# A change to a kernel

A Trainium2 kernel in raw Bass. Each change is traced through the code before it is run; then its result is given, and at the end why.

## The inputs

From the reference program:

~~~python
kernel_name = 'mk_adaln_ffn_d1_seqx_r4_e95f4a'
_drawn_inputs = setup_inputs
def setup_inputs(seed: int=0):
    np.random.seed(seed)
    _w = jnp.asarray
    def _rec_inputs():
        import jax
        import jax.numpy as jnp
        _rk = jax.random.key(seed)
        x = -7.109e-05 + 0.9999 * jax.random.normal(jax.random.fold_in(_rk, 1), (64, 64, 1024), jnp.float32)
        _lenS = 64 - jax.random.randint(jax.random.fold_in(_rk, 7), (64,), 0, max(1, 64 // 4) + 1, jnp.int32)
        _lenS2 = 64 - jax.random.randint(jax.random.fold_in(_rk, 8), (64,), 0, max(1, 64 // 4) + 1, jnp.int32)
        itok_B_0_15 = jax.random.randint(jax.random.fold_in(_rk, 11), (64,), 0, 16, jnp.int32)
        return (x, itok_B_0_15)
    x, itok_B_0_15 = _rec_inputs()
    def _L0_cond_setup():
        import jax, jax.numpy as jnp
        import numpy as np
        B, C, T = (64, 64, 1024)
        S, D = (16, 64)
        key = jax.random.key(seed)
        k1, k2, k3 = jax.random.split(key, 3)
        x = jax.random.normal(k1, (B, C, T), dtype=jnp.float32)
        condition = jax.random.randint(k2, (B,), 0, S, dtype=jnp.int64)
        bound = float(np.sqrt(6.0 / C))
        weights = jax.random.uniform(k3, (S, C, D), dtype=jnp.float32, minval=-bound, maxval=bound)
        return {'x': x, 'condition': condition, 'weights': weights}
    _L0_cond_all = _L0_cond_setup()
    _L0_cond_in = {k: v for k, v in _L0_cond_all.items() if k in ('weights',)}
    del _L0_cond_all
    def _L0_ffn_setup():
        import jax, jax.numpy as jnp
        import numpy as np
        BATCH, SEQ, D = (2, 512, 1024)
        K, TOPK, RANK = (64, 16, 16)
        ALPHA = 32.0
        SCALING = ALPHA / RANK
        key = jax.random.key(seed)
        k1, k2, k3, k4 = jax.random.split(key, 4)
        x = jax.random.normal(k1, (BATCH, SEQ, D), dtype=jnp.float32)
        A = jax.random.normal(k2, (K, RANK, D), dtype=jnp.float32) * 0.02
        B = jax.random.normal(k3, (K, D, RANK), dtype=jnp.float32) * 0.02
        Wr = jax.random.normal(k4, (K, D), dtype=jnp.float32) * 0.02
        return {'x': x, 'A': A, 'B': B, 'Wr': Wr}
    _L0_ffn_all = _L0_ffn_setup()
    _L0_ffn_in = {k: v for k, v in _L0_ffn_all.items() if k in ('A', 'B', 'Wr')}
    del _L0_ffn_all
    return {'x': x, 'itok_B_0_15': itok_B_0_15, 'L0_cond_weights': _L0_cond_in['weights'], 'L0_ffn_A': _L0_ffn_in['A'], 'L0_ffn_B': _L0_ffn_in['B'], 'L0_ffn_Wr': _L0_ffn_in['Wr']}
def setup_inputs(seed=0):
    import zlib
    import numpy as np
    out = dict(_drawn_inputs(seed))
    spreads = {}
    factors = {}
    for name, (base, spread) in spreads.items():
        noise = np.random.default_rng([zlib.crc32(name.encode()), seed]).standard_normal(out[name].shape)
        drawn = base * np.exp(spread * noise) if base else spread * noise
        out[name] = jnp.asarray(drawn.astype(out[name].dtype))
    for name, factor in factors.items():
        out[name] = (out[name] * factor).astype(out[name].dtype)
    return out
~~~

## The kernel

This version passes the check below. Parts that the changes do not touch are left out, as marked.

~~~python
from collections import deque
from contextlib import ExitStack
import concourse.bass as bass
from concourse import mybir
F32 = mybir.dt.float32
F32R = mybir.dt.float32r
I32 = mybir.dt.int32
ALU = mybir.AluOpType
AXIS = mybir.AxisListType
ACT = mybir.ActivationFunctionType
NS = 4
NW = 9
NO = 8
UNITS = 56
WARM = 11
SPREAD = [1, 3, 4, 7, 16, 18, 20, 22]
SENT = -3.4028234663852886e38
TWO = [(), (4, 6), (4, 6), (4, 6)]
LEVEL = (4, 6)
USED = [[*range(28)] + [n for m in range(7) for n in (
    range(56 + 7 * LEVEL.index(m), 63 + 7 * LEVEL.index(m)) if m in TWO[s] else range(28 + 4 * m, 32 + 4 * m))]
    for s in range(NS)]
BASE = [sum(len(u) for u in USED[:s]) for s in range(NS + 1)]
FIRST = ["P2", "P1", "P5", "P3", "P6", "P7", "P4"]
SECOND = ["Q2", "Q1", "Q6", "Q7", "Q4", "Q5", "Q3"]
USES1 = ["y21", "y11", "T1", "y22", "T2", "T3", "T4"]
USES2 = ["G12", "G11", "S2", "S3", "G22", "S1", "S4"]
CHAIN = {"P5", "P3", "P7", "P4", "Q6", "Q7", "Q4", "Q3"}
INTO = {"Q2": (4, 0), "Q1": (4, 0), "Q6": (4, 1), "Q7": (0, 1), "Q4": (0, 0), "Q5": (0, 1), "Q3": (4, 1)}
FORMS = ["b11", "b21", "t2", "t1", "t3", "b22", "t4"]
# ... lines 31 to 33 left out
MADE = [0, 6, 1, 4, 2, 3, 5]
MADE_AT = {4: [16, 17, 20, 21, 22, 23, 24], 6: [0, 2, 4, 6, 12, 13, 15]}
HEAD = [(0, 0, 0), (0, 0, 1), (1, 0, 0), (1, 0, 1), (2, 0, 0), (0, 1, 0), (1, 1, 0), (2, 0, 1), (3, 0, 0), (2, 1, 0),
# ... lines 37 to 40 left out
EARLY, LATE = ((0, 1), (2,), (3,), ()), ((), (0,), (1,), (2, 3))
NONE = ((), (), (), ())
def steps(s, m):
    return 7 if m in TWO[s] else 4
def cond_step(s, m, i):
    step = 4 * m + i
    if s + 1 == NS or i > 3:
        return None
    if s == 0:
        return SPREAD.index(step) if step in SPREAD else None
    return step // 3 if step in range(2, 24, 3) else None
def splits_first(s, m, j):
# ... lines 53 to 66 left out
def splits_second(s, m, c):
    if m == 3 and 4 in TWO[s]:
        return [("G22", k) for k in ((0, 1), (2,), (3,), (4,))[c]]
    if m == 4 and 4 in TWO[s]:
        return [("G22", c + 5)] if c < 2 else [("S1", c - 2)] if c < 6 else []
    if m == 5 and 6 in TWO[s]:
        return [("S4", k) for k in ((0,), (1, 2), (3,), (4,))[c]]
    if m == 6 and 6 in TWO[s]:
        return [("S4", c + 5)] if c < 2 else [("y21", c - 2)] if c < 6 and s + 1 < NS else []
    if m < 6:
        return [(USES2[m + 1], c)]
    return [("y21", c)] if s + 1 < NS else []
def places():
    spare = deque([*range(NO), NO + 4, NO + 5])
    at, before, holder, nth = {}, {}, {}, {}
    def take(name, s, c):
        k = spare.popleft()
        at[name, s, c], before[name, s, c], holder[k] = k, holder.get(k), (name, s, c)
        nth[name, s, c] = len(nth) + 1
    def give(name, s):
        spare.extend(at[name, s, c] for c in range(4))
    for c in range(4):
        take("y21", 0, c)
    for s in range(NS):
        for m in range(7):
            for j in range(4):
                if s == 0 and m >= 5:
                    for k in (NO + 4, NO + 5):
                        if k in spare:
                            spare.remove(k)
# ... lines 97 to 110 left out
        if s == 0:
            spare.extend(range(NO, NO + 4))
    last = {k: [key for key, place in at.items() if place == k and key[1] == 0][-1] for k in (NO + 4, NO + 5)}
    return at, before, nth, last
AT, BEFORE, NTH, LAST_XO = places()
def tile_done(s, m, j):
    return 49 * s + 7 * m + (j + 1 if j < 3 else 7)
def chunk_done(s, m, c):
    return 49 * s + 7 * m + 4 + c
def chunk_done2(s, m, c):
    return 7 * sum(k not in TWO[r] for r in range(s + 1) for k in range(7 if r < s else m)) + 4 + c
def tile_done2(s, m, i):
    return chunk_done2(s, m, 0) - 4 + (i + 1 if i < 3 else 7)
def form_done(s, m, k):
    return 7 * level_before(s, m) + k + 1
def level_before(s, m):
    return sum(len(TWO[r]) for r in range(s)) + TWO[s].index(m)
def split_done(name, s, c):
    m = USES2.index(name) if name in USES2 else 0
    return sum(steps(r, m) for r in range(s)) + c + 1
def outs():
    order = []
    for s in range(NS):
        for m in range(7):
            if m in TWO[s]:
                order += [(s, m, 0, 0), (s, m - 1, 3, 1), *((s, m, i, 0) for i in range(1, 7))]
            elif m + 1 in TWO[s]:
                order += [(s, m, i, r) for i, r in ((0, 0), (1, 0), (0, 1), (1, 1), (2, 0), (3, 0), (2, 1))]
            else:
                order += [(s, m, i, 0) for i in range(4)]
    return {key: n + 1 for n, key in enumerate(order)}
OUTS = outs()
def out_done(s, m, i, r=0):
    return OUTS[s, m, i, r]
def unit_use(n):
    s = max(s for s in range(NS) if BASE[s] <= n)
    return s, USED[s][n - BASE[s]]
def rows_number(s, i, a):
    if s:
        return 16 * s + 2 * i + 2 - a
    return 5 + COND0_ORDER.index((i, a))
def rows_all(s, r, a):
    return 4 if (s, r, a) == (0, 0, 1) else rows_number(s, 4 * r + 3, a)
def f(t):
    return t.bitcast(F32)
def adaln_ffn(nc, x, cond, wts, A, B, Wr, ident, out):
    Wd = nc.dram_tensor("Wd", (UNITS + 14, 128, 1024), F32, kind="Internal").ap()
    xf = x.rearrange("b c t -> (b c) t")
    of = out.rearrange("b c t -> (b c) t")
    with ExitStack() as ctx:
        def sb(name, shape, dt):
            return ctx.enter_context(nc.sbuf_tensor(name, shape, dt))
        def pb(name, shape):
            return ctx.enter_context(nc.psum_tensor(name, shape, F32))
        def sem(name):
            return ctx.enter_context(nc.semaphore(name))
        R = sb("R", [128, 2, 8, 512], F32)
        Cq = sb("Cq", [128, 4, 4, 512], F32)
        Op = sb("Op", [128, NO, 2, 512], F32R)
        Wt = sb("Wt", [128, NW, 2, 512], F32R)
        Q = sb("Q", [128, 8, 1024], F32)
        u = sb("u", [128, 4, 512], F32)
        with nc.sbuf_tensor("BR", [128, 3, 4, 512], F32) as BR:
# ... lines 174 to 176 left out
        with nc.sbuf_tensor("xc", [128, 2, 1024], F32) as xc:
# ... lines 178 to 181 left out
        SG = sb("SG", [128, 2, 512], F32)
        sS = sb("sS", [128, 512], F32)
        G = sb("G", [128, 4, 2, 64], F32)
# ... lines 185 to 195 left out
        S = pb("S", [128, 512])
        T = pb("T", [128, 4, 128])
        p_first, p_second, p_cond, p_two = sem("p_first"), sem("p_second"), sem("p_cond"), sem("p_two")
        p_score, p_sturn, p_gturn = sem("p_score"), sem("p_sturn"), sem("p_gturn")
        a_hi, a_whi, a_rows = sem("a_hi"), sem("a_whi"), sem("a_rows")
        a_prod = {name: sem(f"a_{name}") for name in ("P2", "P1", "P5", "P3")}
        a_s, a_sc, a_exp, a_sg, a_wr = sem("a_s"), sem("a_sc"), sem("a_exp"), sem("a_sg"), sem("a_wr")
        v_lo = {name: sem(f"v_lo_{name}") for name in [*USES1, "y12", *USES2]}
        v_wlo = sem("v_wlo")
        v_prod = {name: sem(f"v_{name}") for name in ("P1", "P6", "P7", "P4")}
        v_t1, v_t2, v_t3, v_t4 = sem("v_t1"), sem("v_t2"), sem("v_t3"), sem("v_t4")
        v_asum = sem("v_asum")
        v_bsum = {name: sem(f"v_{name}") for name in ("T1b", "T2b", "T3b", "T4b")}
        v_gate = [sem(f"v_gate{q}") for q in range(4)]
        v_s1, v_s2, v_s3, v_s4 = sem("v_s1"), sem("v_s2"), sem("v_s3"), sem("v_s4")
        v_two = sem("v_two")
        v_wsum, v_made, a_made = sem("v_wsum"), sem("v_made"), sem("a_made")
        v_out, v_top, v_wbd, v_wr = sem("v_out"), sem("v_top"), sem("v_wbd"), sem("v_wr")
        g_zero = sem("g_zero")
        l_cn, l_id, l_wr = sem("l_cn"), sem("l_id"), sem("l_wr")
        l_x0 = [[sem(f"l_x0{i}{a}") for a in range(2)] for i in range(8)]
        l_x1 = [sem(f"l_x1{n}") for n in range(4)]
        l_an = [[sem(f"l_an{i}{t}") for t in range(2 if i < 4 else 1)] for i in range(8)]
        l_b = [sem(f"l_b{i}") for i in range(4)]
        l_xc = [sem(f"l_xc{i}") for i in range(2)]
        l_w = [sem(f"l_w{i}") for i in range(8)]
        l_q = [sem(f"l_q{i}") for i in range(8)]
        o_q = [sem(f"o_q{i}") for i in range(8)]
        l_t = [sem(f"l_t{i}") for i in range(NW)]
        o_t = [sem(f"o_t{i}") for i in range(NW)]
        o_two = [sem("o_two0"), sem("o_two1")]
        o_made = [sem(f"o_made{i}") for i in range(4)]
        block = ctx.enter_context(nc.Block())
        raws = [BR[:, 0], BR[:, 1], BR[:, 2], u]
        x0 = [raws[i // 2][:, 2 * (i % 2):2 * (i % 2) + 2, :].rearrange("p a b -> p (a b)") for i in range(8)]
        Wa = xc[:, 0, :].rearrange("p (v d) -> p v d", d=64)
        Sw = SG[:, 0, :].rearrange("p (c k) -> p c k", k=64)
        banks = [Cb[:, 0, :], Cb[:, 1, :], S[:, :], T[:, :, :].rearrange("p a n -> p (a n)")]
        def y(k, lo, hi):
            return R[:, k // 2, 4 * (k % 2) + lo:4 * (k % 2) + hi, :]
        def s2_place(s, c):
            return u[:, c, :] if s else R[:, 1, 4 + c, :]
        def part(key, a):
            k = AT[key]
            if key[0] in USES2 and USES2.index(key[0]) in TWO[key[1]]:
                return (Op[:, k, a, :] if k < NO else Ox[:, k - NO, a, :]).rearrange("p (c n) -> p c n", n=256)
            return Op[:, k, a, :] if k < NO else Ox[:, k - NO, a, :] if k < NO + 4 else Xo[:, k - NO - 4, a, :]
        def quarter(block, name):
            c, n = {"b11": (0, 0), "b12": (0, 1), "b21": (1, 0), "b22": (1, 1), "t1": (0, 1), "t2": (0, 0),
                    "t3": (1, 1), "t4": (1, 0)}[name]
            return block[:, 2 * c:2 * c + 2, 256 * n:256 * n + 256]
        def weight2(m, k):
            c, n = [(0, 0), (1, 0), (1, 1), (0, 0), (0, 1), (1, 0), (1, 1)][k]
            return (u if m == 4 else raws[2])[:, 2 * c:2 * c + 2, 256 * n:256 * n + 256]
        def made(m, n):
            if m == 4:
                return raws[1 - n % 4 // 2][:, 2 * (n % 2):2 * (n % 2) + 2, :].rearrange("p a n -> p (a n)")
            return xc[:, n % 2, :]
        def made_before(m):
            return 7 * LEVEL.index(m)
        def stored(m, n):
            return (o_made[n % 4], 16 * (n // 4 + 1)) if m == 4 else (o_made[n % 2], 16 * (n // 2 + 3))
        def made_part(m, n, a):
            return made(m, n)[:, 512 * a:512 * a + 512].rearrange("p (c n) -> p c n", n=256)
        def out2(m, r):
            (tile, half), (t, n) = INTO[SECOND[m]], INTO2[r]
            at = 512 * half + 256 * t
            return Q[:, tile + 2 * n:tile + 2 * n + 2, at:at + 256]
        def places2(m):
            return (Cq[:, 1, :, :], Cq[:, 3, :, :]) if m == 4 else (Cq[:, 2, :, :], u[:, :, :])
        def source(name, s, c):
            if s == 0 and name == "y21":
                return banks[c]
            if name == "S2":
                return s2_place(s, c)
            if name in USES2 and USES2.index(name) in TWO[s]:
                return quarter(places2(USES2.index(name))[FORMS[c][0] == "t"], FORMS[c])
            if name in ("G12", "G22", "G11", "S1", "S3", "S4"):
                return Cq[:, {"G12": 2, "G22": 1, "G11": 3, "S1": 0, "S3": 3, "S4": 2}[name], c, :]
            k = {"y11": 0, "T1": 0, "T2": 0, "y21": 1, "T4": 1, "y12": 2, "T3": 2, "y22": 3}[name]
            return y(k, c, c + 1)[:, 0, :]
        def unit_source(n):
            m, j = n // 4, n % 4
            if m < 7:
                return (Q[:, j, 512:1024], Q[:, j, 0:512], Cq[:, 2, j, :], Q[:, j, 512:1024], Q[:, j, 0:512],
                        Q[:, j + 4, 0:512], Q[:, j + 4, 512:1024])[m]
            return (u[:, j, :], BR[:, 0, j, :], BR[:, 0, j, :], BR[:, 1, j, :], u[:, j, :], BR[:, 0, j, :],
                    BR[:, 2, j, :])[m - 7]
        def w_landed(n):
            return 16 * len([i for i in range(UNITS, n + 1) if i % NW == n % NW])
        def w_used(n):
            s, i = unit_use(n)
            if i >= UNITS:
                return p_two, form_done(s, LEVEL[(i - UNITS) // 7], (i - UNITS) % 7)
            m, j = i // 4, i % 4
            return (p_first, tile_done(s, m, j)) if m < 7 else (p_second, chunk_done2(s, m - 7, j))
        def operand_used(name, s, c):
            if name == "y12":
                return p_score, 7 * s + 4 + c
            if name in USES1:
                return p_first, chunk_done(s, USES1.index(name), c)
            if USES2.index(name) in TWO[s]:
                return p_two, form_done(s, USES2.index(name), c)
            return p_second, chunk_done2(s, USES2.index(name), c)
        def bank_read(s, m, j, second):
            if second and m or not second and not m:
                s, m, second = (s, m - 1, True) if second else (s - 1, 6, True)
            else:
                m, second = (6, False) if second else (m - 1, False)
            if second and m in TWO[s]:
                return v_out, (out_done(s, m, 1), out_done(s, m, 6), out_done(s, m, 5), out_done(s, m - 1, 3, 1))[j]
            if second:
                return v_out, out_done(s, m, j)
            return (v_prod if FIRST[m] in v_prod else a_prod)[FIRST[m]], 4 * s + j + 1
        def an_landed(i, a):
            return (l_an[i][0], 16) if i >= 4 else (l_an[i][a], 32 if (i, a) == (0, 1) else 16)
        def x0_load(e, i, a):
            e.dma_start(x0[i][:, 512 * a:512 * a + 512], xf[128 * i:128 * i + 128, 512 * a:512 * a + 512]
                        ).then_inc(l_x0[i][a], 16)
        def x1_load(e, n):
            lo, b = 2 * (n % 2), n // 2
            e.dma_start(raws[lo // 2].rearrange("p (i a) n -> p i a n", a=2)[:, 0:2, 1, 256 * b:256 * b + 256],
                        xf[128 * lo:128 * lo + 256, 512 + 256 * b:768 + 256 * b].rearrange("(i p) n -> p i n", p=128)
                        ).then_inc(l_x1[n], 16)
        def an_load(e, i, a, n=1):
            e.dma_start(Q[:, i, 512 * a:512 * (a + n)], A[i, :, 512 * a:512 * (a + n)]).then_inc(l_an[i][a], 16)
        @block.sync
        def _(e):
            which_regs = [e.alloc_register(f"w{b}") for b in range(8)]
            loaded = [UNITS]
            def weights_load(used):
                while loaded[0] < BASE[NS] and loaded[0] - NW < used:
                    n = loaded[0]
                    k, had = n % NW, n - NW
                    e.wait_ge(*w_used(had))
                    if had < UNITS:
                        e.wait_ge(o_t[k], 16 * (had // NW + 1))
                    i = unit_use(n)[1]
                    if n < BASE[2] and i < UNITS:
                        e.wait_ge(o_t[i % NW], 16 * (i // NW + 1))
                    elif n < BASE[2]:
                        m, at = LEVEL[(i - UNITS) // 7], MADE.index((i - UNITS) % 7)
                        e.wait_ge(*stored(m, at))
                    e.dma_start(f(Wt[:, k, :, :]).rearrange("p a b -> p (a b)"), Wd[i]).then_inc(l_t[k], 16)
                    loaded[0] += 1
            def unit_store(n):
                e.wait_ge(v_wlo, n + 1)
                e.dma_start(Wd[n], f(Wt[:, n % NW, :, :]).rearrange("p a b -> p (a b)")).then_inc(o_t[n % NW], 16)
            def made_store(m, n):
                e.wait_ge(v_made, made_before(m) + n + 1)
                e.dma_start(Wd[UNITS + 7 * LEVEL.index(m) + MADE[n]], made(m, n)).then_inc(o_made[n % 4 if m == 4 else n % 2], 16)
            def cond_weights(s, half):
                e.load(which_regs, cnd[0:1, 16 * s + 8 * half:16 * s + 8 * half + 8])
                which = [e.snap(r, min_val=0, max_val=15) for r in which_regs]
                for b in range(8):
                    i, h = 4 * half + b // 2, b % 2
                    e.wait_ge(p_cond, rows_number(s - 1, i, 0 if s > 1 or i < 4 else 1))
                    e.dma_start(wbd[64 * h:64 * h + 64, i, 64 * h:64 * h + 64],
                                wts[64 * h:64 * h + 64, bass.ds(which[b], 1), :].rearrange("c a d -> c (a d)")
                                ).then_inc(l_w[i], 16)
            def x_load(s, i):
                k, n = i % 2, 8 * s + i
                if i >= 2:
                    e.wait_ge(p_cond, rows_number(s, i - 2, 0))
                elif s > 1:
                    e.wait_ge(p_cond, rows_number(s - 1, 6 + i, 0))
                    if s == 2:
                        e.wait_ge(*stored(6, 6 - i))
                else:
                    e.wait_ge(*operand_used(*LAST_XO[NO + 4 + k]))
                e.dma_start(xc[:, k, :], xf[128 * n:128 * n + 128, :]).then_inc(l_xc[k], 16)
            def q_load(s, i):
                n = 8 * s + i
                e.dma_start(Q[:, i, :], xf[128 * n:128 * n + 128, :]).then_inc(l_q[i], 16)
            def q_store(s, i, lo, hi):
                n = 8 * s + i
                e.dma_start(of[128 * n:128 * n + 128, lo:hi], Q[:, i, lo:hi]).then_inc(o_q[i], 16)
            e.dma_start(cnd[:, :], cond.rearrange("(a b) -> a b", a=1)).then_inc(l_cn, 16)
            x1_load(e, 0)
            x1_load(e, 2)
            e.dma_start(Q[0:64, 0, 512:1024], A[0, 0:64, 512:1024]).then_inc(l_an[0][1], 16)
            an_load(e, 1, 1)
            x0_load(e, 1, 0)
            e.dma_start(SG[:, 0, :], Wr).then_inc(l_wr, 16)
            x0_load(e, 3, 0)
            an_load(e, 4, 0, 2)
            x0_load(e, 4, 0)
            x0_load(e, 5, 0)
            an_load(e, 6, 0, 2)
            x0_load(e, 6, 0)
            x0_load(e, 7, 0)
            an_load(e, 3, 0)
            an_load(e, 7, 0, 2)
            e.dma_start(idn[:, :], ident[:, :]).then_inc(l_id, 16)
            for i in range(4, 8):
                x0_load(e, i, 1)
            for n in range(4):
                unit_store(n)
            e.wait_ge(l_cn, 16)
            e.wait_ge(g_zero, 2)
            for s in range(NS):
                more = s + 1 < NS
                for m in range(7):
                    for j in range(4):
                        step = 4 * m + j
                        weights_load(BASE[s] + step)
                        if s == 1 and step - 1 in MADE_AT[6]:
                            made_store(6, MADE_AT[6].index(step - 1))
                        if s == 0 and 6 <= step < 10:
                            q = 9 - step
                            e.wait_ge(a_rows, max(rows_all(0, q // 2, 0), rows_all(0, q // 2, 1)))
                            e.dma_start(raws[q].rearrange("p a b -> p (a b)"),
                                        B[(1, 1, 0, 0)[q], (0, 1, 1, 0)[q]]).then_inc(l_b[q], 16)
                        if s and 8 <= step < 16:
                            if step < 12:
                                e.wait_ge(o_q[step - 8], 16 * s)
# ... lines 412 to 417 left out
                        if s == 0 and 16 <= step < 20:
                            e.wait_ge(v_wlo, 17 + j)
                            q_load(0, j)
                        if s == 0 and 24 <= step < 28:
                            e.wait_ge(v_wlo, 25 + j)
                            q_load(0, 4 + j)
                        if more and step in (16, 20):
# ... lines 425 to 429 left out
                for m, name in enumerate(SECOND):
                    for i in range(steps(s, m)):
                        step = 4 * m + i
                        weights_load(BASE[s] + USED[s].index(UNITS + 7 * LEVEL.index(m) + i if m in TWO[s] else 28 + 4 * m))
                        if s == 0 and step - 1 in MADE_AT[4]:
                            made_store(4, MADE_AT[4].index(step - 1))
                        if s == 0 and m < 6:
                            unit_store(32 + step)
# ... lines 438 to 441 left out
                        if s and i == 2 and m < 6 and m not in TWO[s]:
                            weights_load(BASE[s] + USED[s].index(28 + 4 * m) + 4)
                        if m == 6 and m in TWO[s]:
                            if i in (1, 5, 6):
# ... lines 446 to 458 left out
        def _(e):
            e.memset(sS[:, :], 0.0).then_inc(g_zero, 1)
            e.memset(wbd[:, :, :], 0.0).then_inc(g_zero, 1)
        @block.tensor
        def _(e):
            def cond_half(s, src, i, a):
                v = rows_number(s, i, a)
                b = (v + 1) % 2
                e.wait_ge(a_rows, v - 2 if v > 6 else v - 4)
                for c in range(4):
                    t = e.matmul(Cb[:, b, 128 * c:128 * c + 128], src[:, 512 * a + 128 * c:512 * a + 128 * c + 128],
                                 wbd[:, i, :], start=True, stop=True)
                t.then_inc(p_cond, 1)
            def first(s, m, j):
                fresh = FIRST[m] not in CHAIN
# ... lines 474 to 479 left out
                else:
                    e.wait_ge(v_wlo, n + 1)
                for c in range(4):
                    if j == 0:
# ... lines 484 to 490 left out
            def head():
                for n, (c, a, z) in enumerate(HEAD):
                    if a:
                        e.wait_ge(v_wlo, 1)
                    else:
                        e.wait_ge(a_whi, 1)
# ... lines 497 to 503 left out
            def second(s, m, i):
                fresh = SECOND[m] not in CHAIN
                e.wait_ge(*bank_read(s, m, i, True))
                for c in range(4):
                    n = BASE[s] + USED[s].index(28 + 4 * m + c)
                    k = n % NW
                    if i == 0:
# ... lines 511 to 513 left out
                        else:
                            e.wait_ge(v_wlo, n + 1)
                    for a, z in ((0, 0), (0, 1), (1, 0)):
                        t = e.matmul(Pb[:, i, :], part((USES2[m], s, c), a)[:, 128 * i:128 * i + 128], Wt[:, k, z, :],
# ... lines 518 to 521 left out
            def two(s, m, k):
                n = BASE[s] + USED[s].index(UNITS + 7 * LEVEL.index(m) + k)
                at = n % NW
                e.wait_ge(v_lo[USES2[m]], split_done(USES2[m], s, k))
# ... lines 526 to 541 left out
            def score(name, s, a, begin):
                for c in range(4):
                    e.wait_ge(v_lo[name], 4 * s + c + 1)
                    for z in (1, 0):
                        t = e.matmul(S[:, :], WrT[:, 4 * a + c, :], part((name, s, c), z),
                                     start=begin and (c, z) == (0, 1), stop=not begin and (c, z) == (3, 0))
                    if name == "y12" or c == 3:
                        t.then_inc(p_score, 1)
# ... lines 550 to 552 left out
            for c in range(4):
                for i in range(4):
# ... lines 555 to 558 left out
                    t = e.matmul(banks[c][:, 128 * i:128 * i + 128], x0[i][:, 512 + 128 * c:640 + 128 * c],
                                 wbd[:, i, :], start=True, stop=True)
                t.then_inc(p_cond, 1)
            for s in range(NS):
                more = s + 1 < NS
# ... lines 564 to 578 left out
                        if (m, j) == (3, 0):
                            e.wait_ge(a_s, 2 * s + 1)
                            score("y22", s, 1, True)
                        if (m, j) == (3, 0 if s else 1):
                            score("y12", s, 0, False)
                        if (m, j) in ((1, 1), (3, 1 if s else 2)):
                            h = 2 * s + (m == 3)
                            e.wait_ge(a_s, h + 1)
                            if h:
                                e.wait_ge(a_sg, h)
                            else:
                                e.wait_ge(a_rows, 4)
                                e.wait_ge(l_id, 16)
                            for i in range(4):
                                t = e.transpose(T[:, i, :], sS[:, 128 * i:128 * i + 128], idn[:, :])
                            t.then_inc(p_sturn, 1)
                        if (m, j) in ((2, 3), (4, 3) if s else (5, 0)):
                            h = 2 * s + (m > 3)
                            e.wait_ge(v_top, 10 * h + 10)
                            for i in range(4):
                                t = e.transpose(T[:, i, :], G[:, i, :, :].rearrange("p a k -> p (a k)"), idn[:, :])
                            t.then_inc(p_gturn, 1)
                        if s == 0:
                            for i, a in COND0.get(4 * m + j, ()):
                                if i >= 4 and a == 0:
                                    e.wait_ge(v_wbd, 2 * i + 2)
                                e.wait_ge(l_x0[i][a], 16)
                                cond_half(0, x0[i], i, a)
                for m in range(7):
                    for i in range(steps(s, m)):
                        step = 4 * m + i
                        if m in TWO[s]:
                            two(s, m, i)
                        else:
                            second(s, m, i)
                        k = cond_step(s, m, i)
                        if k is not None:
                            e.wait_ge(l_w[k], 32 * (s + 1))
                            e.wait_ge(l_xc[k % 2], 16 * (4 * s + k // 2 + 1 + (k % 2 == 0)))
                            for a in (1, 0):
                                cond_half(s + 1, xc[:, k % 2, :], k, a)
        @block.scalar
        def _(e):
            def place_free(key):
                if BEFORE[key]:
                    e.wait_ge(*operand_used(*BEFORE[key]))
                elif AT[key] == NO + 4:
                    e.wait_ge(v_wbd, 16)
                elif NO <= AT[key] < NO + 4:
                    e.wait_ge(v_wlo, UNITS)
                    for n in range(3, 7):
                        e.wait_ge(*stored(4, n))
            def hi(name, s, c):
                e.copy(part((name, s, c), 0), source(name, s, c)).then_inc(a_hi, 1)
            def made_hi(m, n):
                if n >= (4 if m == 4 else 2):
                    e.wait_ge(*stored(m, n - (4 if m == 4 else 2)))
                elif m == 6:
                    e.wait_ge(p_cond, rows_number(1, 6 + n, 0))
                else:
                    e.wait_ge(v_wlo, 48 if n < 2 else 52)
                if n > 2:
                    e.wait_ge(v_wsum, 4 * LEVEL.index(m) + n - 2)
                e.copy(made_part(m, n, 0).bitcast(F32R), weight2(m, MADE[n])).then_inc(a_made, 1)
            def unit_hi(n):
                if n >= NW:
                    e.wait_ge(*w_used(n - NW))
                    e.wait_ge(o_t[n % NW], 16 * (n // NW))
                e.copy(Wt[:, n % NW, 0, :], unit_source(n)).then_inc(a_whi, 1)
            def cond_copy(s, i, a):
                v = rows_number(s, i, a)
                e.wait_ge(p_cond, v)
                if s:
                    e.wait_ge(v_lo["T4"], 4 * s)
                    if s == 1 and i >= 4:
                        e.wait_ge(v_s4, 4)
                e.copy(R[:, i // 4, 4 * a:4 * a + 4, 128 * (i % 4):128 * (i % 4) + 128],
                       Cb[:, (v + 1) % 2, :].rearrange("p (c n) -> p c n", n=128)).then_inc(a_rows, 1)
            def hi_first(name, s, c):
                place_free((name, s, c))
                if name == "y11":
                    e.wait_ge(a_rows, rows_all(s, 0, 0))
                elif name == "T1":
                    e.wait_ge(v_t1, s + 1)
                elif name == "y22":
                    e.wait_ge(a_rows, rows_all(s, 1, 1))
                elif name == "y12":
                    e.wait_ge(a_rows, rows_all(s, 1, 0))
                elif name == "T2":
                    e.wait_ge(v_t2, 4 * s + c + 1)
                elif name == "T3":
                    e.wait_ge(v_t3, s + 1)
                elif name == "T4":
                    e.wait_ge(v_t4, s + 2 if s else 1 + c // 2)
                elif name == "G12":
                    e.wait_ge(v_gate[2], 4 * s + c + 1)
                hi(name, s, c)
            def hi_second(name, s, c):
                place_free((name, s, c))
                if name == "y21":
                    e.wait_ge(a_rows, rows_all(s, 0, 1))
                elif name == "G11":
                    e.wait_ge(v_gate[3], 4 * s + c + 1)
                elif name == "S2":
                    e.wait_ge(v_s2, 4 * s + c + 1)
# ... lines 684 to 687 left out
                elif name == "G22":
                    e.wait_ge(v_two, 4 * level_before(s, 4) + SUMS2.index(FORMS[c]) + 1)
                elif name == "S1":
                    e.wait_ge(v_s1, 4 * s + c + 1)
                elif name == "S4" and (6 not in TWO[s] or FORMS[c][0] == "b"):
                    e.wait_ge(v_s4, 4 * s + 4 if s else c + 1)
                elif name == "S4":
                    e.wait_ge(v_two, 4 * level_before(s, 6) + SUMS2.index(FORMS[c]) + 1)
                hi(name, s, c)
            e.dma_start(Wa, wts).then_inc(l_xc[0], 16)
# ... lines 698 to 710 left out
            for c in range(4):
                place_free(("y21", 0, c))
                e.wait_ge(p_cond, c + 1)
                hi("y21", 0, c)
                if c == 1:
# ... lines 716 to 729 left out
            for s in range(NS):
                more = s + 1 < NS
                for m, name in enumerate(FIRST):
                    for j in range(4):
                        if s == 0:
# ... lines 735 to 741 left out
                            unit_hi(n)
                        for key in splits_first(s, m, j):
                            hi_first(key[0], s, key[1])
                        if s == 1 and 4 * m + j in MADE_AT[6]:
                            made_hi(6, MADE_AT[6].index(4 * m + j))
                        if (m, j) in ((1, 3), (3, 3) if s else (4, 0)):
                            h = 2 * s + (m > 1)
# ... lines 749 to 774 left out
                        if name in a_prod and (s == 0 or j % 2):
# ... lines 776 to 779 left out
                            elif name == "P3":
                                e.wait_ge(v_wlo, 9 + j)
                                e.wait_ge(v_asum, 4 * j + 3)
                            e.copy(Cq[:, {"P2": 1, "P1": 0, "P5": 3, "P3": 2}[name], j + 1 - n:j + 1, :],
# ... lines 784 to 787 left out
                for m in range(7):
                    for i in range(steps(s, m)):
# ... lines 790 to 804 left out
                        if s == 0 and step in MADE_AT[4]:
                            made_hi(4, MADE_AT[4].index(step))
                        for name, c in splits_second(s, m, i):
                            hi_second(name, s + (name == "y21"), c)
# ... lines 809 to 813 left out
        def _(e):
            def add(to, one, two, on, op=ALU.add, n=1):
                e.tensor_tensor(to, one, two, op).then_inc(on, n)
            def lo(name, s, c):
                e.wait_ge(a_hi, NTH[name, s, c])
                add(part((name, s, c), 1), source(name, s, c), f(part((name, s, c), 0)), v_lo[name], ALU.subtract)
            def made_lo(m, n):
                e.wait_ge(a_made, made_before(m) + n + 1)
                add(made_part(m, n, 1).bitcast(F32R), weight2(m, MADE[n]), made_part(m, n, 0), v_made, ALU.subtract)
                a11, a12, a21, a22 = weight2(m, 0), weight2(m, 1), weight2(m, 4), weight2(m, 6)
                if n == 1:
                    if m == 6:
                        e.wait_ge(v_wlo, UNITS)
                    add(a21, a11, a21, v_wsum, ALU.subtract)
                elif n == 2:
                    e.wait_ge(v_made, made_before(m) + 3)
                    e.wait_ge(v_wsum, 4 * LEVEL.index(m) + 1)
                    add(a22, a22, a21, v_wsum, ALU.subtract)
                    e.wait_ge(v_wsum, 4 * LEVEL.index(m) + 2)
                    add(a11, a22, a11, v_wsum)
                elif n == 3:
# ... lines 835 to 854 left out
                    add(quarter(to, "t4"), quarter(b, "b21"), quarter(to, "t2"), v_two, ALU.subtract)
            def unit_lo(n):
                e.wait_ge(a_whi, n + 1)
                add(Wt[:, n % NW, 1, :], unit_source(n), f(Wt[:, n % NW, 0, :]), v_wlo, ALU.subtract)
            def sum_t1(s):
                e.wait_ge(v_lo["y11"], 4 * s + 4)
                e.wait_ge(a_rows, rows_all(s, 1, 0))
                add(y(0, 0, 4), y(2, 0, 4), y(0, 0, 4), v_t1, ALU.subtract)
            def sum_t2(s, c):
                e.wait_ge(v_lo["T1"], 4 * s + c + 1)
                e.wait_ge(a_rows, rows_all(s, 1, 1))
                add(y(0, c, c + 1), y(3, c, c + 1), y(0, c, c + 1), v_t2, ALU.subtract)
            def sum_t3(s):
                e.wait_ge(v_lo["y12"], 4 * s + 4)
                add(y(2, 0, 4), y(3, 0, 4), y(2, 0, 4), v_t3, ALU.subtract)
            def sum_t4(s, lo, hi):
                e.wait_ge(v_t2, 4 * s + hi)
                add(y(1, lo, hi), y(1, lo, hi), y(0, lo, hi), v_t4, ALU.subtract)
            def sums_a(j):
                A11, A12, A21, S1 = Q[:, j, 0:512], Q[:, j, 512:], Q[:, j + 4, 0:512], Cq[:, 2, j, :]
                e.wait_ge(*an_landed(4 + j, 0))
                add(S1, A21, Q[:, j + 4, 512:], v_asum)
                e.wait_ge(v_asum, 4 * j + 1)
                e.wait_ge(*an_landed(j, 0))
                add(A21, A11, A21, v_asum, ALU.subtract)
                e.wait_ge(v_asum, 4 * j + 2)
                e.wait_ge(v_wlo, 5 + j)
                add(A11, S1, A11, v_asum, ALU.subtract)
                e.wait_ge(v_asum, 4 * j + 3)
                e.wait_ge(v_wlo, 1 + j)
                add(A12, A12, A11, v_asum, ALU.subtract)
            def gated(s, q, j, h):
                if q == 1:
                    e.wait_ge(v_prod["P1"], 4 * s + j + 1)
                elif q == 2:
                    e.wait_ge(v_prod["P6"], 4 * s + j + 1)
                elif q == 3:
                    e.wait_ge(v_prod["P7"], 4 * s + j + 1)
                else:
                    e.wait_ge(v_prod["P4"], 4 * s + j + 1)
                e.wait_ge(a_sg, 2 * s + h + 1)
                add(Cq[:, q, j, :], Cq[:, q, j, :], SG[:, h, :], v_gate[q], ALU.mult)
            def sum_s2(s, c):
                e.wait_ge(v_gate[0], 4 * s + c + 1)
                e.wait_ge(v_gate[3], 4 * s + c + 1)
                if s == 0:
                    e.wait_ge(v_t3, 1)
                elif s == 1:
                    e.wait_ge(v_made, 7)
                else:
                    e.wait_ge(v_lo["S4"], split_done("S4", s - 1, 6))
                add(s2_place(s, c), Cq[:, 0, c, :], Cq[:, 3, c, :], v_s2, ALU.subtract)
            def cond_first(half):
                e.load(first_regs, cnd[0:1, 8 * half:8 * half + 8])
                which = [e.snap(r, min_val=0, max_val=15) for r in first_regs]
                for b in range(8):
                    i, h = 4 * half + b // 2, b % 2
                    if (half, b) == (0, 0):
                        e.wait_ge(l_xc[0], 16)
                        e.wait_ge(g_zero, 2)
                    e.tensor_copy(wbd[64 * h:64 * h + 64, i, 64 * h:64 * h + 64],
                                  Wa[64 * h:64 * h + 64, bass.ds(which[b], 1), :].rearrange("c a d -> c (a d)")
                                  ).then_inc(v_wbd, 1)
            def top_a(h):
                e.wait_ge(a_sc, h + 1)
                add(sc[:, :, :], T[:, :, 0:64], sc[:, :, :], v_top)
                e.wait_ge(v_top, 10 * h + 1)
                for i in range(4):
                    t = e.max(m1[:, i, :], sc[:, i, :])
                t.then_inc(v_top, 1)
                e.wait_ge(v_top, 10 * h + 2)
                e.tensor_scalar(nm[:, :], m1[:, :, 0], -1.0, None, ALU.mult).then_inc(v_top, 1)
            def top_b(h):
                for i in range(4):
                    t = e.match_replace(s4[:, i, :], m1[:, i, :], sc[:, i, :], SENT)
                t.then_inc(v_top, 1)
                e.wait_ge(v_top, 10 * h + 4)
                for i in range(4):
                    t = e.max(m2[:, i, :], s4[:, i, :])
                t.then_inc(v_top, 1)
                e.wait_ge(v_top, 10 * h + 5)
                for i in range(4):
                    t = e.match_replace(s4[:, i, :], m2[:, i, :], s4[:, i, :], SENT)
                t.then_inc(v_top, 1)
            def top_c(h):
                e.wait_ge(v_top, 10 * h + 6)
                e.wait_ge(a_exp, h + 1)
                e.scalar_tensor_tensor(out=Ex, in0=s4[:, :, :], scalar=SENT, in1=Ex, op0=ALU.is_equal, op1=ALU.mult
                                       ).then_inc(v_top, 1)
                e.wait_ge(v_top, 10 * h + 7)
                e.tensor_reduce(den[:, :], Ex, AXIS.X, ALU.add).then_inc(v_top, 1)
                e.wait_ge(v_top, 10 * h + 8)
                e.reciprocal(den[:, :], den[:, :]).then_inc(v_top, 1)
                e.wait_ge(v_top, 10 * h + 9)
                for a in (1, 0):
                    t = e.scalar_tensor_tensor(
                        out=G[:, :, a, :], in0=Ex, scalar=2.0,
# ... lines 952 to 1019 left out
            for s in range(NS):
                for m in range(7):
                    for j in range(4):
# ... lines 1023 to 1031 left out
                        if s == 1 and 4 * m + j in MADE_AT[6]:
                            made_lo(6, MADE_AT[6].index(4 * m + j))
                        if m == 0 and j == 3:
                            if s:
# ... lines 1036 to 1078 left out
                for m in range(7):
                    for c in range(steps(s, m)):
# ... lines 1081 to 1087 left out
                        if s == 0 and step in MADE_AT[4]:
                            made_lo(4, MADE_AT[4].index(step))
                        if s == 0 and m < 6:
                            unit_lo(32 + step)
                            if m == 2:
                                e.wait_ge(v_wlo, 29 + c)
                                e.wait_ge(v_bsum["T2b"], c + 1)
                                add(u[:, c, :], u[:, c, :], BR[:, 0, c, :], v_bsum["T4b"], ALU.subtract)
                            if step in (3, 4, 5, 6):
                                n = step - 3
                                e.wait_ge(v_wlo, 33 + n)
                                e.wait_ge(v_bsum["T3b"], 1 + n // 2)
                                add(BR[:, 0, n, :], BR[:, 0, n, :], BR[:, 1, n, :], v_bsum["T2b"])
                            elif step in (15, 16, 17, 18):
                                n = step - 15
                                e.wait_ge(v_wlo, 37 + n)
                                e.wait_ge(v_bsum["T4b"], n + 1)
                                add(BR[:, 0, n, :], BR[:, 2, n, :], BR[:, 0, n, :], v_bsum["T1b"], ALU.subtract)
# ... lines 1106 to 1141 left out
def kernel(x, itok_B_0_15, L0_cond_weights, L0_ffn_A, L0_ffn_B, L0_ffn_Wr):
# ... lines 1143 to 1154 left out
    for name, a in given.items():
        a = np.ascontiguousarray(a)
        arrays[f"in_{name}"] = a
        args.append(nc.dram_tensor(f"in_{name}", a.shape, mybir.dt.from_np(a.dtype), kind="ExternalInput").ap())
    args.append(nc.dram_tensor("out_0", (64, 64, 1024), F32, kind="ExternalOutput").ap())
# ... lines 1160 to 1163 left out
~~~

## The check

Each version is built for the chip and then run in the instruction-level simulator with its race detector on. The run must end, and the outputs must be finite and agree with the reference within bounds. A version can fail by a data race, a semaphore race, a deadlock, NaN or inf, wrong values, a read of memory that it has not written, or a refusal by the build. The simulator fills memory that was never written with NaN and refuses most reads of bytes that still belong to an earlier tile.

## Change 1, to the kernel above

~~~diff
--- before.py
+++ after.py
@@ -250,11 +250,13 @@
         def made(m, n):
             if m == 4:
                 return raws[1 - n % 4 // 2][:, 2 * (n % 2):2 * (n % 2) + 2, :].rearrange("p a n -> p (a n)")
+            if n % 4 > 1:
+                return u[:, 2 * (n % 2):2 * (n % 2) + 2, :].rearrange("p a n -> p (a n)")
             return xc[:, n % 2, :]
         def made_before(m):
             return 7 * LEVEL.index(m)
         def stored(m, n):
-            return (o_made[n % 4], 16 * (n // 4 + 1)) if m == 4 else (o_made[n % 2], 16 * (n // 2 + 3))
+            return o_made[n % 4], 16 * (n // 4 + 1 + (0 if m == 4 else 1 if n % 4 == 3 else 2))
         def made_part(m, n, a):
             return made(m, n)[:, 512 * a:512 * a + 512].rearrange("p (c n) -> p c n", n=256)
         def out2(m, r):
@@ -343,7 +345,7 @@
                 e.dma_start(Wd[n], f(Wt[:, n % NW, :, :]).rearrange("p a b -> p (a b)")).then_inc(o_t[n % NW], 16)
             def made_store(m, n):
                 e.wait_ge(v_made, made_before(m) + n + 1)
-                e.dma_start(Wd[UNITS + 7 * LEVEL.index(m) + MADE[n]], made(m, n)).then_inc(o_made[n % 4 if m == 4 else n % 2], 16)
+                e.dma_start(Wd[UNITS + 7 * LEVEL.index(m) + MADE[n]], made(m, n)).then_inc(o_made[n % 4], 16)
             def cond_weights(s, half):
                 e.load(which_regs, cnd[0:1, 16 * s + 8 * half:16 * s + 8 * half + 8])
                 which = [e.snap(r, min_val=0, max_val=15) for r in which_regs]
@@ -360,7 +362,7 @@
                 elif s > 1:
                     e.wait_ge(p_cond, rows_number(s - 1, 6 + i, 0))
                     if s == 2:
-                        e.wait_ge(*stored(6, 6 - i))
+                        e.wait_ge(*stored(6, 4 + i))
                 else:
                     e.wait_ge(*operand_used(*LAST_XO[NO + 4 + k]))
                 e.dma_start(xc[:, k, :], xf[128 * n:128 * n + 128, :]).then_inc(l_xc[k], 16)
@@ -624,15 +626,18 @@
                     e.wait_ge(*operand_used(*BEFORE[key]))
                 elif AT[key] == NO + 4:
                     e.wait_ge(v_wbd, 16)
-                elif NO <= AT[key] < NO + 4:
-                    e.wait_ge(v_wlo, UNITS)
-                    for n in range(3, 7):
-                        e.wait_ge(*stored(4, n))
             def hi(name, s, c):
                 e.copy(part((name, s, c), 0), source(name, s, c)).then_inc(a_hi, 1)
             def made_hi(m, n):
-                if n >= (4 if m == 4 else 2):
-                    e.wait_ge(*stored(m, n - (4 if m == 4 else 2)))
+                if n >= 4:
+                    e.wait_ge(*stored(m, n - 4))
+                elif m == 6 and n > 1:
+                    e.wait_ge(v_made, 7)
+                elif m == 6 and n == 0:
+                    e.wait_ge(v_wlo, UNITS)
+                    for k in range(3, 7):
+                        e.wait_ge(*stored(4, k))
+                    e.wait_ge(p_cond, rows_number(1, 6, 0))
                 elif m == 6:
                     e.wait_ge(p_cond, rows_number(1, 6 + n, 0))
                 else:
@@ -900,7 +905,7 @@
                 if s == 0:
                     e.wait_ge(v_t3, 1)
                 elif s == 1:
-                    e.wait_ge(v_made, 7)
+                    e.wait_ge(*stored(6, 6 if c < 2 else 3))
                 else:
                     e.wait_ge(v_lo["S4"], split_done("S4", s - 1, 6))
                 add(s2_place(s, c), Cq[:, 0, c, :], Cq[:, 3, c, :], v_s2, ALU.subtract)
~~~

### Trace

1. Hunks in order.
   - `made`: for m == 6 and n % 4 > 1 (n = 2, 3, 6) the staging moves from `xc` to a half of `u`.
   - `stored` and `made_store`: m == 6 now counts on `o_made[0..3]`.
   - `x_load`: for s == 2 it waits on `stored(6, 4 + i)`.
   - `place_free`: the branch for places 8..11 (`Ox`) is removed.
   - `made_hi`: waits are rearranged for m == 6, and n == 0 takes over the removed waits.
   - `sum_s2`: for s == 1 it waits on `stored(6, 6 if c < 2 else 3)` in place of `v_made` 7.

2. Slots of level 6. n = 0 and 4 use `xc[:, 0]`. n = 1 and 5 use `xc[:, 1]`. n = 2 and 6 have n % 2 = 0 and use `u[:, 0:2]`. n = 3 uses `u[:, 2:4]`. The merged shape is 128 x 1024, as with the `raws` slices of level 4, and `u` is F32 [128, 4, 512]. The bitcast to F32R for ScalarE and VectorE writes already applies to `raws`. Shapes and operands are legal.

3. Semaphore arithmetic. Level 4 puts n = 0, 4 on `o_made[0]` (16, 32), n = 1, 5 on `[1]` (16, 32), n = 2, 6 on `[2]` (16, 32), and n = 3 on `[3]` (16). Level 6 by the new formula gives n = 0, 1, 2 → 16 * 3 = 48, n = 4, 5, 6 → 16 * 4 = 64, and n = 3 → 16 * (0 + 1 + 1) = 32. Every value equals the true running sum.

4. Can two stores be in flight on one `o_made`, so that a wait is met by mixed increments? The Trainium skill's DMA page warns of exactly that. `made_hi(6, 0)` waits for `stored(4, 3..6)`, which is 16 on `[3]` and 32 on `[0]`, `[1]`, `[2]`. Each level 6 store is gated by `v_made`, which follows `a_made`, which follows that wait. The second stores n = 4, 5, 6 follow `e.wait_ge(*stored(m, n - 4))`. Each semaphore has one open store at a time.

5. Is `u` free when ScalarE writes `made(6, 2)` at step 4 of s = 1? In s = 0, `u` is raw B, the source of units 28..31 and 44..47, the target of the `T4b` subtraction, and `weight2(4, k)`. ScalarE has waited for `v_wlo` 56 at step 0, which covers the units. `v_made` 7 is the increment of `made_lo(4, 6)`, whose `made_hi(4, 6)` waited for `v_wsum` 4, so the weight sums that the later copies need have landed. `s2_place(0, c)` lies in `R`, and `TWO[0]` is empty, so `places2(6)` is not used in s = 0. The part of `made_lo` at n = 3 is left out; a sum it makes beyond `v_wsum` 4 would be invisible, but no copy waits for one. Closed by `e.wait_ge(v_made, 7)`; n = 3 uses the same line.

6. Reuse within level 6. n = 4 (step 12) overwrites `xc[:, 0]` after `stored(6, 0)`, n = 5 (step 13) after `stored(6, 1)`, and n = 6 (step 15) overwrites `u[:, 0:2]` after `stored(6, 2)`. Sync issues those stores at steps 1, 3 and 5. A store waits for `v_made`, hence the residual write has landed too. Sources: n = 2 copies a12, quarter (1, 0), while VectorE's n == 1 sum writes a21, quarter (0, 1), so dropping `stored(6, 0)` there exposes nothing. n = 3 still waits for `v_wsum` 5, n = 4 for 6, n = 5 for 7 and n = 6 for 8.

7. `made_hi(6, 1)` falls past n > 1 and n == 0 into `rows_number(1, 7, 0)`, the old wait. n == 0 keeps `rows_number(1, 6, 0)`. `xc` is therefore not overwritten while TensorE reads it.

8. The removed `Ox` guard. `Ox` takes space that `BR` held, where level 4's staged blocks live, so its first write must follow `v_wlo` 56 and stores (4, 3..6). Is a place 8..11 written before `made_hi(6, 0)`? In `places`, `spare.extend(range(NO, NO + 4))` runs at the end of s = 0, so no s = 0 key and no `y21` of s = 1 gets one. At step 0 of s = 1 `hi_first` runs before `made_hi(6, 0)`, so a step-0 key on an `Ox` place would escape the wait.

9. Counting the free list. With both `Xo` places withdrawn, eight `Op` places remain at the end of s = 0. `y21` of s = 1 holds four and S4 held the other four. `popleft` hands out the older entries before 8..11. The `give` calls and `splits_first` are partly left out. On the printed structure the four S4 places stand first, enough for the four `y11` pieces, so 8 goes to a later key. From step 1 on, ScalarE has passed the moved wait. VectorE writes the low part only after `a_hi`. What is printed gives no early write.

10. Could the moved wait deadlock? `made_store(4, 6)` is issued by Sync at step 25 of s = 0's second half (`step - 1` = 24, the last of `MADE_AT[4]`), and unit 55 is finished by VectorE at step 23 there. Both producers precede s = 1 in program order. ScalarE's own part, `made_hi(4, 6)`, is at step 24. No cycle follows from the printed lines.

11. `x_load(2, i)`: the last store out of `xc[:, 0]` is n = 4 and out of `xc[:, 1]` is n = 5, which is `4 + i`. The old version waited on `stored(6, 6)` and `stored(6, 5)`, whose stores Sync issues at steps 16 and 14. The new targets are issued at steps 13 and 14, so Sync cannot be waiting on a store that it has yet to issue.

12. `sum_s2(1, c)`: c = 0, 1 write `u[:, 0]`, `u[:, 1]`, last staged by n = 6. c = 2, 3 write `u[:, 2]`, `u[:, 3]`, staged by n = 3. The waits are `o_made[2]` 64 and `o_made[3]` 32, matching halves. VectorE reaches this after `v_gate[0]`, whose input is P4, m = 6. `made_lo(6, 6)` is at step 15, so it is behind already. Sync's store at step 16 needs only `weights_load` of tiles up to step 15 and its Q traffic (partly left out), neither of which visibly needs S2 of the same s.

13. Later users of `u`: `places2(6)` for s = 1 belongs to the second half. VectorE will already have passed all four `sum_s2` waits. For s = 2 and 3 the wait on `v_lo["S4"]` is untouched.

14. `weights_load` reads Wd rows after `stored(m, at)` for n < `BASE[2]`, with the corrected semaphores. A level 4 wait of 32 on `o_made[2]` remains valid when the count is 48 or 64.

15. Weighing. The riskiest new access is ScalarE's write of the `Ox` places without their own guard; `for k in range(3, 7): e.wait_ge(*stored(4, k))` at step 0 of s = 1 closes it, given the free-list order of step 9. The second is S2 over `u`, closed by `stored(6, 6 if c < 2 else 3)`. No fault was found, and the version is expected to pass; the residual risk is a race from a hidden early `Ox` key.

Verdict before the run: it passes the check (chance of passing: 89 in 100).

### Result

The version passed the check. It also gave the right result on a Trainium2 chip.

## Why change 1 passed

A near version failed with a semaphore race:

~~~text
SemaphoreRace: Activation (I-6268) waits for semaphore $251 o_made1 >= 32, which can be met by SP (I-420) (incremented it to 32) and also by SP (I-459) (incremented it to 48): on hardware the wait may pass after either.
~~~

From that version to this one:

~~~diff
--- before.py
+++ after.py
@@ -627,8 +627,4 @@
                 elif AT[key] == NO + 4:
                     e.wait_ge(v_wbd, 16)
-                elif NO <= AT[key] < NO + 4:
-                    e.wait_ge(v_wlo, UNITS)
-                    for n in range(3, 7):
-                        e.wait_ge(*stored(4, n))
             def hi(name, s, c):
                 e.copy(part((name, s, c), 0), source(name, s, c)).then_inc(a_hi, 1)
@@ -638,4 +634,9 @@
                 elif m == 6 and n > 1:
                     e.wait_ge(v_made, 7)
+                elif m == 6 and n == 0:
+                    e.wait_ge(v_wlo, UNITS)
+                    for k in range(3, 7):
+                        e.wait_ge(*stored(4, k))
+                    e.wait_ge(p_cond, rows_number(1, 6, 0))
                 elif m == 6:
                     e.wait_ge(p_cond, rows_number(1, 6 + n, 0))
~~~

The fragile point is that levels 4 and 6 now share all four `o_made` semaphores. `stored(4, 5)` means `o_made[1]` at 32, and the store of `made(6, 1)` raises the same semaphore to 48.

The near version kept the level 4 waits in `place_free`, reached only at a key on an `Ox` place. Its message shows Activation waiting for `o_made1 >= 32`, which SP I-420 (to 32) or I-459 (to 48) can meet. Only `made_store` raises `o_made`, and by `stored` the totals 32 and 48 on `o_made[1]` are the stores of `made(4, 5)` and `made(6, 1)`.

This version puts `for k in range(3, 7)` with `e.wait_ge(*stored(4, k))` ahead of the copy in `made_hi(6, 0)`. `made_store` waits for `v_made`, which needs that copy (and, for a later store, the copies up to its own), so no level 6 store can be issued until ScalarE has seen every level 4 total.

The deciding rule is in the message: one wait must not be meetable by different increments whose order the program has not yet settled. The Trainium skill's DMA page gives the chip reason: two DMAs in flight on one semaphore can fill a count before the first has landed.

The original kernel also had the `place_free` waits. There `made_hi(6, 2)` waited for `stored(6, 0)`, 48 on `o_made[0]`, a store that SP issued after the one of `made(4, 5)`, which likely settled `o_made[1]` before the `Ox` key; the key's step is not printed.

The trace in hindsight. The forecast was right. Step 4 decided it: `made_hi(6, 0)` waits for the four level 4 totals and every level 6 store hangs on that copy through `a_made` and `v_made`. The recount of step 3 holds: 16 on `o_made[3]` and 32 on the other three after level 4, then 32 on `o_made[3]` and 48 on the others, then 64 for n = 4, 5, 6.



Steps 8 and 9 rested on partly left-out lines of `places` and `splits_first` for the first `Ox` key, and step 8 on an unprinted allocation of `Ox`. Steps 12 and 13 leaned on unprinted positions of the Sync traffic and the sums. The pass settles these doubts for the simulated run, and the correct result on a Trainium2 chip agrees.

To carry over. When staged stores of a later phase are moved onto semaphores that an earlier phase used, check that the earlier totals have been waited for before the first later store on the same semaphore can be issued, not only that the totals add up. A wait for an earlier total may then still come later, as the level 4 waits in `weights_load` do.
